# A change to a kernel

A Trainium2 kernel in raw Bass. Each change is traced through the code before it is run; then its result is given, and at the end why.

## The inputs

The reference program's inputs, by name, type and shape:

~~~text
x: float32 [128, 64, 1024]
itok_B_0_7: int32 [128]
itok_B_2182_4065: int32 [128]
itok_B_78_3631: int32 [128]
_lenS: int32 [128]
L0_cond_W_sess: float32 [8, 64, 128]
L0_cond_b_sess: float32 [8, 128]
L0_cond_W2: float32 [128, 64]
L0_cond_b2: float32 [64]
L1_cond_log_dt: float32 [64]
L1_cond_C: float32 [64, 64, 2]
L1_cond_log_A_real: float32 [64, 64]
L1_cond_A_imag: float32 [64, 64]
L1_cond_D: float32 [64]
~~~

## The kernel

This version passes the check below. Parts that the changes do not touch are left out, as marked.

~~~python
import math
from contextlib import ExitStack
import concourse.bass as bass
from concourse import mybir
ALU = mybir.AluOpType
ACT = mybir.ActivationFunctionType
AX_X = mybir.AxisListType.X
F32 = mybir.dt.float32
F16 = mybir.dt.float16
I32 = mybir.dt.int32
P = 128
SCALE = 256.0
UNSCALE = 1.0 / (SCALE * SCALE)
MAGIC = 12582912.0
TWO_PI_PARTS = (6.28125, 0.0019353071795864769)
LN2_PARTS = (0.693359375, -2.12194440054691e-04)
PI_BELOW = 3.1415925
def build_cond_residual(
    nc: bass.Bass,
    x: bass.AP,
    session_ids: bass.AP,
    seq_lens: bass.AP,
# ... lines 23 to 34 left out
):
    B, H, T = x.shape
    S, _, HID = W_sess.shape
    N = A_imag.shape[1]
    assert B == P and HID == P and 2 * H == P and 2 * N == P
    HALF = T // 2
    PAIRS = B // 2
    NB = T // P
    TA = TB = 32
    LOW, HIGH = 4, 8
    TIMES = 2 * (LOW + HIGH)
    assert TA * TB == T and HALF == 512 and LOW * HIGH == TA == TB
    KROW = T + P
    x1_dram = nc.dram_tensor("x1_scratch", (H, B, T), F32).ap()
    k_scratch = nc.dram_tensor("k_halves", (2, H, KROW), F16)
    k_dram = k_scratch.ap()
    NX = 8
    NS = 4
    NT = 4
    AHEAD = 2
    with ExitStack() as ctx:
        def sb(name, shape, dt):
            return ctx.enter_context(nc.sbuf_tensor(name, shape, dt))
        def sem(name):
            return ctx.enter_context(nc.semaphore(name))
        psum = ctx.enter_context(nc.psum_tensor("psum", [P, 8, HALF], F32))
        ident = sb("ident", [P, P], F32)
        iota_t = sb("iota_t", [P, T], F32)
        chan_of_part = sb("chan_of_part", [P, 1], F32)
        part_index = sb("part_index", [P, 1], F32)
# ... lines 65 to 87 left out
        zeros16 = sb("zeros16", [H, P], F16)
# ... lines 89 to 100 left out
        low = sb("low", [P, 4, H, LOW], F32)
        gmat = sb("gmat", [P, H, TA], F32)
        emat = sb("emat", [P, H, TB], F32)
        outer = sb("outer", [P, H, TA], F32)
        is_top = sb("is_top", [P, 1], F32)
        is_bottom = sb("is_bottom", [P, 1], F32)
        k_hi = sb("k_hi", [TA, H, TB], F16)
        k_lo = sb("k_lo", [TA, H, TB], F16)
        d_all = sb("d_all", [TA, H], F32)
        is_last = sb("is_last", [TA, 1], F32)
        d_last = sb("d_last", [TA, H], F32)
        xt = sb("xt", [P, NX, T], F32)
        xs = sb("xs", [P, NS, 2, T], F16)
        hid = sb("hid", [P, 2, 2, T], F32)
        tmp = sb("tmp", [P, T], F32)
        toep = sb("toep", [P, NT, 2, T], F16)
        u_hi = sb("u_hi", [P, 2, NB, P], F16)
        u_lo = sb("u_lo", [P, 2, NB, P], F16)
        ys = sb("ys", [P, 2, T], F32)
        s_ids = sem("s_ids")
        s_par = sem("s_par")
        s_wraw = sem("s_wraw")
        s_small = sem("s_small")
        s_iota = sem("s_iota")
        s_ident0 = sem("s_ident0")
# ... lines 126 to 139 left out
        s_inv = sem("s_inv")
        s_pool = sem("s_pool")
        s_parC = sem("s_parC")
        s_trig = sem("s_trig")
        s_gmat = sem("s_gmat")
        s_kmm = sem("s_kmm")
        s_ksplit = sem("s_ksplit")
        s_kstored = sem("s_kstored")
        x_loaded = [sem(f"x_loaded{n}") for n in range(NX)]
        x1_stored = [sem(f"x1_stored{n}") for n in range(NX)]
        scale_copied = sem("scale_copied")
        hi_by_act = [sem(f"hi_by_act{j}") for j in range(2)]
        hi_by_pool = sem("hi_by_pool")
# ... lines 153 to 161 left out
        u_hi_done = sem("u_hi_done")
        u_split = sem("u_split")
        conv_done = sem("conv_done")
        y_scaled = sem("y_scaled")
        out_ready = sem("out_ready")
        mask_ready = sem("mask_ready")
        act_passed = sem("act_passed")
        pool_passed = sem("pool_passed")
        dve_passed = sem("dve_passed")
        tmp_done = sem("tmp_done")
        def hid_banks(j):
            return psum[:, 2 * j:2 * j + 2, :]
        def mlp_banks(s):
            return psum[:, 4 + 2 * (s % 2):6 + 2 * (s % 2), :]
        def flat(banks):
            return banks.rearrange("p a n -> p (a n)")
        def turn_bank(q):
            return psum[:, q, :]
        def y_banks(h):
            return psum[:, 2 + 2 * (h % 2):4 + 2 * (h % 2), :].rearrange("p a n -> p (a n)")
        mask = psum[:, 6:8, :].rearrange("p a n -> p (a n)")
        small_col = {}
        def sm(name):
            if name not in small_col:
                small_col[name] = len(small_col)
            return small[:, small_col[name], :]
        kpsum = psum[0:TA, 4:8, :].rearrange("p a n -> p (a n)").rearrange("p (h b) -> p h b", b=TB)
        STEPS = PAIRS // NX
        K_STEP = 5
        RECIPROCAL_STEP = 1
        POOL_TURN = 3
        POOL_PAIR = POOL_TURN * NX
        CSTEPS = H // NX
        block = ctx.enter_context(nc.Block())
        @block.sync
        def _(sp):
            for ap, src in ((sid_i, session_ids), (cnt_i, channel_counts), (seq_i, seq_lens)):
                sp.dma_start(ap[:], src.partition_broadcast(P)).then_inc(s_ids, 16)
            sp.dma_start(len_i[:], conv_lens.rearrange("(b a) -> b a", a=1)).then_inc(s_ids, 16)
            for j in range(2):
                sp.dma_start(ws_raw[j * H:(j + 1) * H, :, :], W_sess.rearrange("s c d -> c s d")).then_inc(s_wraw, 16)
            def load_x(p, slot):
                sp.dma_start(xt[:, slot, :], x[bass.ds(2 * p, 2)].rearrange("b c t -> (b c) t")).then_inc(x_loaded[slot], 16)
            def store_x1(p, slot):
                for j in range(2):
                    sp.dma_start(x1_dram[:, bass.ds(2 * p + j, 1), :].rearrange("c b t -> (c b) t"),
                                 xt[j * H:(j + 1) * H, slot, :]).then_inc(x1_stored[slot], 16)
            def stage1_step(i, first, last):
                for s in range(NX):
                    p = i * NX + s
                    sp.wait_ge(x1_ready, p + 1)
                    store_x1(p, s)
                    if not (last and s > 0):
                        nxt = (s + NX - 1) % NX
                        if not (first and s == 0):
                            sp.wait_ge(x1_stored[nxt], 32 * (i + (1 if s > 0 else 0)))
                            load_x(p + NX - 1, nxt)
                    if last and 0 < s <= NT:
                        load_toeplitz(s - 1, s - 1)
            def store_kernel():
                sp.wait_ge(s_zeros, 1)
                sp.wait_ge(s_ksplit, 2)
                for half, src in enumerate((k_hi, k_lo)):
                    sp.dma_start(k_dram[half, :, 0:T].rearrange("h (a b) -> a h b", b=TB), src[:]).then_inc(s_kstored, 16)
                    sp.dma_start(k_dram[half, :, T:KROW], zeros16[:]).then_inc(s_kstored, 16)
            def load_toeplitz(h, slot):
                row = k_dram[:, bass.ds(h, 1), :]
                sp.dma_start(toep[:, slot % NT, :, :], bass.AP(k_scratch, row.offset, [[1, P], [H * KROW, 2], [1, T]])
                             ).then_inc(t_loaded[slot % NT], 16)
            for s in range(NX):
                load_x(s, s)
            stage1_step(0, True, False)
            with sp.Fori(1, K_STEP + 1) as i:
                stage1_step(i, False, False)
            store_kernel()
            with sp.Fori(K_STEP + 1, STEPS - 1) as i:
                stage1_step(i, False, False)
            sp.wait_ge(s_kstored, 64)
            stage1_step(STEPS - 1, False, True)
            def load_channel(h, slot):
                sp.dma_start(xt[:, slot, :], x1_dram[bass.ds(h, 1)].rearrange("a b t -> (a b) t")).then_inc(c_loaded[slot], 16)
            def store_out(h, slot):
                sp.dma_start(out[:, bass.ds(h, 1), :].rearrange("b a t -> (b a) t"), xt[:, slot, :]).then_inc(out_stored[slot], 16)
            def stage2_step(i, first, last):
                for s in range(NX):
                    h = i * NX + s
                    sp.wait_ge(out_ready, h + 1)
                    store_out(h, s)
                    if not (last and s > 0) and not (first and s == 0):
                        nxt = (s + NX - 1) % NX
                        sp.wait_ge(out_stored[nxt], 16 * (i + (1 if s > 0 else 0)))
                        load_channel(h + NX - 1, nxt)
                    if not (last and s + NT >= NX):
                        load_toeplitz(h + NT, s)
# ... lines 256 to 282 left out
            def link(ins):
                done[0] += 1
                ins.then_inc(s_pool, 1)
                pool.wait_ge(s_pool, done[0])
# ... lines 287 to 318 left out
            def over_times(v):
                return (v.unsqueeze(2).to_broadcast([P, H, TIMES]), times[:].unsqueeze(1).to_broadcast([P, H, TIMES]))
# ... lines 321 to 336 left out
            def over_high(dst, high):
                shape = [P, H, HIGH, LOW]
                spread_low = lambda t: t.unsqueeze(2).to_broadcast(shape)
                spread_high = lambda t: t[:, :, high].unsqueeze(3).to_broadcast(shape)
                split = lambda t: t.rearrange("p h (x y) -> p h x y", y=LOW)
                mul(split(dst), spread_low(u), spread_high(tab_c))
                link(mul(split(outer[:]), spread_low(v), spread_high(tab_im)))
                return add(dst, dst, outer[:])
# ... lines 345 to 391 left out
            def copy_scales(i):
                nc.gpsimd.tensor_copy(scale_now[:], channel_scale[:, bass.ds(i * NX, NX)]).then_inc(scale_copied, 1)
            def split_hi(i, s):
                p = i * NX + s
                pool.wait_ge(x_loaded[s], 16 * (i + 1))
                pool.wait_ge(h_ready, 2 * (p - NS) + 2)
                if s == 0:
                    pool.wait_ge(scale_copied, i - POOL_TURN + 1)
                pool.sem_inc(pool_passed, 1)
                nc.gpsimd.tensor_scalar(xs[H:P, s % NS, 1, :], xt[H:P, s, :], scale_now[H:P, s:s + 1], 1.0,
                                        ALU.mult, ALU.mult).then_inc(hi_by_pool, 1)
            def step(i, first):
                if not first:
                    pool.wait_ge(hi_by_pool, NX * i - POOL_PAIR)
                copy_scales(i)
                for s in range(NX):
                    split_hi(i, s)
# ... lines 409 to 412 left out
        def _(act):
            act.dma_start(bs_sb[:], b_sess).then_inc(s_small, 16)
            for ap, src in ((par[:, 0:N], log_A_real), (par[:, N:2 * N], A_imag),
                            (par[:, 2 * N:4 * N], C.rearrange("h n z -> h (n z)")), (ex[:, 0, :], log_dt.partition_broadcast(P))):
                act.dma_start(ap, src).then_inc(s_par, 16)
            act.dma_start(w2_sb[:], W2).then_inc(s_small, 16)
            for j in range(2):
                act.dma_start(b2_col[j * H:(j + 1) * H, :], b2.rearrange("(s a) -> s a", a=1)).then_inc(s_small, 16)
            act.dma_start(d_all[:], D.partition_broadcast(TA)).then_inc(s_small, 16)
            def split_hi(i, s, j, first):
                p = i * NX + s
                q = slice(j * H, (j + 1) * H)
                act.wait_ge(x_loaded[s], 16 * (i + 1))
                if not (first and s < NS):
                    act.wait_ge(h_ready, 2 * (p - NS) + 2)
                act.sem_inc(act_passed, 1)
                nc.scalar.activation(xs[q, s % NS, j, :], xt[q, s, :], ACT.Copy,
                                     scale=channel_scale[q, bass.ds(p, 1)]).then_inc(hi_by_act[j], 1)
            def step(i, first, last):
                for s in range(NX):
                    p = i * NX + s
                    for j in range(2):
                        act.wait_ge(h_ready, 2 * p + j + 1)
                        if j == 0 and not (first and s < 2):
                            act.wait_ge(o_ready, p - 1)
                        act.sem_inc(act_passed, 1)
                        nc.scalar.activation(hid[:, s % 2, j, :], flat(hid_banks(j)), ACT.Gelu,
                                             bias=bias_all[:, bass.ds(2 * p + j, 1)],
                                             scale=UNSCALE).then_inc(gelu_done, 1)
                        over, slot = divmod(s + AHEAD + 1, NX)
                        static = isinstance(i, int)
                        if not (last and over) and (j == 0 or static and p + AHEAD + 1 < POOL_PAIR):
                            split_hi(i + over, slot, j, first and not over)
# ... lines 446 to 448 left out
            for s in range(AHEAD + 1):
                for j in range(2):
                    split_hi(0, s, j, True)
            act.wait_ge(s_bias, 1)
            step(0, True, False)
            act.wait_ge(s_re, 1)
            nc.scalar.activation(sm("t_step"), sm("re"), ACT.Tanh, scale=0.5).then_inc(s_trig, 1)
            act.wait_ge(s_tables, 1)
            nc.scalar.activation(tab_re[:], tab_re[:], ACT.Exp).then_inc(s_trig, 1)
            one = LOW - 2
            nc.scalar.activation(sm("sin_half"), tab_im[:, :, one], ACT.Sin, scale=0.5).then_inc(s_trig, 1)
            nc.scalar.activation(sm("sin"), tab_im[:, :, one], ACT.Sin).then_inc(s_trig, 1)
            nc.scalar.activation(tab_c[:], tab_im[:], ACT.Sin, scale=0.5).then_inc(s_trig, 1)
            act.wait_ge(s_trig, 5)
            nc.scalar.activation(tab_im[:], tab_im[:], ACT.Sin).then_inc(s_trig, 1)
            for i in range(1, POOL_TURN):
                step(i, False, False)
            with act.Fori(POOL_TURN, STEPS - 1) as i:
                step(i, False, False)
            step(STEPS - 1, False, True)
            def split_hi(i, s, first):
                h = i * NX + s
                for q in range(2):
                    act.wait_ge(turned, 2 * h + q + 1)
                    if q == 0 and not (first and s < 2):
                        act.wait_ge(conv_done, h - 1)
                    nc.scalar.activation(u_hi[:, s % 2, q * (NB // 2):(q + 1) * (NB // 2), :].rearrange("p k b -> p (k b)"),
                                         turn_bank(q), ACT.Copy, scale=SCALE).then_inc(u_hi_done, 1)
            def unscale(h, s, first):
                act.wait_ge(conv_done, h + 1)
                if not (first and s < 2):
                    act.wait_ge(out_ready, h - 1)
                y = y_banks(s)
                nc.scalar.activation(ys[:, s % 2, :], bass.AP(y.tensor, y.offset + T - 1, [y.ap[0], [-1, T]]), ACT.Copy, scale=UNSCALE).then_inc(y_scaled, 1)
            def step2(i, first, last):
                for s in range(NX):
                    if s < NX - 1:
                        split_hi(i, s + 1, first)
                    elif not last:
                        split_hi(i + 1, 0, False)
                    unscale(i * NX + s, s, first)
            split_hi(0, 0, True)
            step2(0, True, False)
            with act.Fori(1, CSTEPS - 1) as i:
                step2(i, False, False)
            step2(CSTEPS - 1, False, True)
        @block.vector
        def _(dve):
            chain = [0]
            def link(ins):
                chain[0] += 1
                ins.then_inc(s_chain, 1)
                dve.wait_ge(s_chain, chain[0])
            V = nc.vector
            V.memset(zeros16[:], 0.0).then_inc(s_zeros, 1)
            dve.wait_ge(s_par, 64)
            c_parts = par[:, 2 * N:4 * N].rearrange("h (n z) -> h n z", z=2)
            for k, v in enumerate((par[:, 0:N], par[:, N:2 * N], c_parts[:, :, 0], c_parts[:, :, 1])):
                ins = V.tensor_copy(par2[:, k], v.unsqueeze(1).to_broadcast([H, 2, N]))
            ins.then_inc(s_par2, 1)
            dve.wait_ge(s_iota, 6)
            V.tensor_scalar(is_bottom[:], part_index[:], float(N), None, ALU.is_ge)
            V.tensor_scalar(is_top[:], part_index[:], float(N), None, ALU.is_lt)
            V.tensor_scalar(is_last[:], part_index[0:TA, :], float(TA - 1), None, ALU.is_equal)
            dve.wait_ge(s_parT, 1)
            V.tensor_copy(parT[:], psum[:, 6, 0:4 * H].rearrange("p (k h) -> p k h", k=4)).then_inc(s_parC, 1)
            dve.wait_ge(s_ids, 64)
            V.tensor_copy(chan_of_part[0:H, :], part_index[0:H, :])
            V.tensor_scalar(chan_of_part[H:P, :], part_index[H:P, :], float(-H), None, ALU.add)
            V.tensor_copy(sid_f[:], sid_i[:])
# ... lines 519 to 525 left out
            link(V.tensor_copy(seq_min_i[:], seq_min[:, 0:1]))
            V.tensor_scalar(onehot[:], sid_f[0:S, :], part_index[0:S, 0:1], None, ALU.is_equal).then_inc(s_onehot, 1)
            V.tensor_scalar(w_offset_f[:], sid_f[0:1, :], float(S - 1), 0.0, ALU.min, ALU.max)
            link(V.tensor_scalar(live[:], cnt_f[:], chan_of_part[:, 0:1], SCALE, ALU.is_gt, ALU.mult))
            V.tensor_scalar(w_offset[:], w_offset_f[:], 2.0 * HID, None, ALU.mult).then_inc(s_offset, 1)
            for j in range(2):
                q = slice(j * H, (j + 1) * H)
                ins = V.tensor_copy(channel_scale[q, :], live[q, :].rearrange("p (n j) -> p n j", j=2)[:, :, j])
            ins.then_inc(s_scale, 1)
            dve.wait_ge(s_wraw, 32)
            link(V.tensor_scalar(w_tab[:, :, 0, :], ws_raw[:], SCALE, None, ALU.mult))
            V.scalar_tensor_tensor(out=w_tab[:, :, 1, :], in0=ws_raw[:], scalar=SCALE, in1=w_tab[:, :, 0, :],
                                   op0=ALU.mult, op1=ALU.subtract).then_inc(s_wsplit, 1)
            dve.wait_ge(s_biasmm, 1)
            V.tensor_copy(bias_all[:], psum[:, 7, 0:B]).then_inc(s_bias, 1)
            def reciprocals():
                dve.wait_ge(s_abs2, 1)
                dve.wait_ge(s_trig, 1)
                link(V.tensor_scalar(sm("one_minus_t"), sm("t_step"), -1.0, 1.0, ALU.mult, ALU.add))
                V.reciprocal(sm("inv"), sm("abs2"))
                V.reciprocal(sm("inv_t"), sm("one_minus_t")).then_inc(s_inv, 1)
            def split_kernel():
                dve.wait_ge(s_small, 80)
                link(V.tensor_scalar(d_last[:], d_all[:], 1.0, is_last[:, 0:1], ALU.add, ALU.mult))
                dve.wait_ge(s_kmm, 1)
                link(V.tensor_tensor(kpsum[:, :, TB - 1], kpsum[:, :, TB - 1], d_last[:], ALU.add))
                V.tensor_scalar(k_hi[:], kpsum, SCALE, None, ALU.mult).then_inc(s_ksplit, 1)
                dve.wait_ge(s_ksplit, 1)
                V.scalar_tensor_tensor(out=k_lo[:].rearrange("p h b -> p (h b)"), in0=kpsum.rearrange("p h b -> p (h b)"),
                                       scalar=SCALE, in1=k_hi[:].rearrange("p h b -> p (h b)"),
                                       op0=ALU.mult, op1=ALU.subtract).then_inc(s_ksplit, 1)
            def split_lo(i, s, by_pool):
                p = i * NX + s
                for j in range(2):
                    q = slice(j * H, (j + 1) * H)
                    other = slice((1 - j) * H, (2 - j) * H)
                    if j == 1 and by_pool:
                        dve.wait_ge(hi_by_pool, p - POOL_PAIR + 1)
                    else:
                        dve.wait_ge(hi_by_act[j], p + 1)
                    V.scalar_tensor_tensor(out=xs[other, s % NS, j, :], in0=xt[q, s, :],
                                           scalar=channel_scale[q, bass.ds(p, 1)],
                                           in1=xs[q, s % NS, j, :], op0=ALU.mult, op1=ALU.subtract).then_inc(x_split, 1)
            def add_mlp(i, s, masked):
                p = i * NX + s
                dve.wait_ge(o_ready, p + 1)
                if not masked:
                    V.scalar_tensor_tensor(out=xt[:, s, :], in0=flat(mlp_banks(s)), scalar=b2_col[:, 0:1],
# ... lines 574 to 580 left out
                V.scalar_tensor_tensor(out=tmp[:], in0=iota_t[:], scalar=seq_pair[:, bass.ds(p, 1)],
                                       in1=tmp[:], op0=ALU.is_lt, op1=ALU.mult).then_inc(tmp_done, 1)
                dve.wait_ge(tmp_done, 2 * p + 2)
                V.tensor_tensor(xt[:, s, :], xt[:, s, :], tmp[:], ALU.add).then_inc(x1_ready, 1)
            def step(i, last, masked):
                for s in range(NX):
                    over, slot = divmod(s + AHEAD, NX)
                    if not (last and over):
                        split_lo(i + over, slot, not isinstance(i, int) or i + over >= POOL_TURN)
                    add_mlp(i, s, masked)
            def stage1(masked):
                for s in range(AHEAD):
                    split_lo(0, s, False)
                for i in range(RECIPROCAL_STEP):
                    step(i, False, masked)
                reciprocals()
                for i in range(RECIPROCAL_STEP, K_STEP):
                    step(i, False, masked)
                split_kernel()
                with dve.Fori(K_STEP, STEPS - 1) as i:
                    step(i, False, masked)
                step(STEPS - 1, True, masked)
            shortest = dve.value_load(seq_min_i[0:1, 0:1])
            before = chain[0]
            with dve.If(shortest < T):
                stage1(True)
            chain[0] = before
            with dve.Else():
                stage1(False)
            dve.wait_ge(x1_ready, PAIRS)
            V.tensor_scalar(mask, iota_t[:], len_f[:, 0:1], None, ALU.is_lt).then_inc(mask_ready, 1)
            dve.wait_ge(mask_ready, 1)
            def split_u(i, s):
                h = i * NX + s
                for q in range(2):
                    blocks = slice(q * (NB // 2), (q + 1) * (NB // 2))
                    dve.wait_ge(u_hi_done, 2 * h + q + 1)
                    V.scalar_tensor_tensor(out=u_lo[:, s % 2, blocks, :].rearrange("p k b -> p (k b)"),
                                           in0=turn_bank(q), scalar=SCALE,
                                           in1=u_hi[:, s % 2, blocks, :].rearrange("p k b -> p (k b)"),
                                           op0=ALU.mult, op1=ALU.subtract).then_inc(u_split, 1)
            def finish(h, s):
                dve.wait_ge(y_scaled, h + 1)
                dve.sem_inc(dve_passed, 1)
                V.copy_predicated(xt[:, s, :], mask.bitcast(I32), ys[:, s % 2, :]).then_inc(out_ready, 1)
            def step2(i, last):
                for s in range(NX):
                    if s < NX - 1:
                        split_u(i, s + 1)
                    elif not last:
                        split_u(i + 1, 0)
                    finish(i * NX + s, s)
            split_u(0, 0)
            with dve.Fori(0, CSTEPS - 1) as i:
                step2(i, False)
            step2(CSTEPS - 1, True)
        @block.tensor
        def _(pe):
            M = nc.tensor.matmul
            pe.wait_ge(s_par2, 1)
            pe.wait_ge(s_ident, 1)
            for k in range(4):
                ins = nc.tensor.transpose(psum[:, 6, k * H:(k + 1) * H], par2[:, k].rearrange("h a n -> h (a n)"),
                                          ident[0:H, 0:H])
            ins.then_inc(s_parT, 1)
            pe.wait_ge(s_small, 80)
            pe.wait_ge(s_onehot, 1)
            M(psum[:, 7, 0:B], bs_sb[:], onehot[:], start=True, stop=True).then_inc(s_biasmm, 1)
            w_flat = w_tab[:].rearrange("p s h d -> p (s h d)")
            def offsets(i):
                _, values = nc.values_load_multi_w_load_instructions(
                    w_offset[0:1, bass.ds(i * 2 * NX, 2 * NX)], engines=[mybir.EngineType.PE],
                    min_val=0, max_val=(S - 1) * 2 * HID,
                    skip_runtime_bounds_check_because="w_offset is clamped to the table where it is made")
                return values
            def hidden(i, s, j, first, at):
                p = i * NX + s
                pe.wait_ge(x_split, 2 * p + j + 1)
                if not (first and s == 0):
                    pe.wait_ge(gelu_done, 2 * (p - 1) + j + 1)
                for bank in range(2):
                    cols = slice(bank * HALF, (bank + 1) * HALF)
                    for half in range(2):
                        ins = M(hid_banks(j)[:, bank, :], w_flat[:, bass.ds(at[2 * s + j] + half * HID, HID)],
                                xs[:, s % NS, j, cols], start=(half == 0), stop=(half == 1))
                ins.then_inc(h_ready, 1)
            def output(p, s, first):
                pe.wait_ge(gelu_done, 2 * p + 2)
                if not first:
                    pe.wait_ge(x1_ready, p - 1)
                for bank in range(2):
                    for j in range(2):
                        ins = M(mlp_banks(s)[j * H:(j + 1) * H, bank, :], w2_sb[:],
                                hid[:, s % 2, j, bank * HALF:(bank + 1) * HALF], start=True, stop=True)
                ins.then_inc(o_ready, 1)
            def step(i, first, behind_kernel):
                at = offsets(i)
                for s in range(NX):
                    for j in range(2):
                        hidden(i, s, j, first, at)
                    if s == 1 and behind_kernel:
                        pe.wait_ge(s_ksplit, 2)
                    if not (s == 0 and (first or behind_kernel)):
                        output(i * NX + s - 1, (s - 1) % NX, first and s < 3)
            pe.wait_ge(s_offset, 1)
            pe.wait_ge(s_wsplit, 1)
            step(0, True, False)
            with pe.Fori(1, K_STEP) as i:
                step(i, False, False)
            output(K_STEP * NX - 1, NX - 1, False)
            pe.wait_ge(s_gmat, 1)
            pe.wait_ge(x1_ready, K_STEP * NX)
            for h in range(H):
                ins = M(kpsum[:, h, :], gmat[:, h, :], emat[:, h, :], start=True, stop=True)
            ins.then_inc(s_kmm, 1)
            step(K_STEP, False, True)
            with pe.Fori(K_STEP + 1, STEPS) as i:
                step(i, False, False)
            output(PAIRS - 1, NX - 1, False)
            def turn(i, s, first):
                h = i * NX + s
                pe.wait_ge(c_loaded[s], 16 * (i + 1))
                for q in range(2):
                    if not (first and s == 0):
                        pe.wait_ge(u_split, 2 * (h - 1) + q + 1)
                    for b in range(NB // 2):
                        k = q * (NB // 2) + b
                        ins = nc.tensor.transpose(turn_bank(q)[:, b * P:(b + 1) * P], xt[:, s, k * P:(k + 1) * P], ident[:])
                    ins.then_inc(turned, 1)
            def conv(i, s, first):
                h = i * NX + s
                pe.wait_ge(t_loaded[s % NT], 16 * (i * (NX // NT) + s // NT + 1))
                pe.wait_ge(u_split, 2 * h + 2)
                if not (first and s < 2):
                    pe.wait_ge(y_scaled, h - 1)
                y = y_banks(s)
                for k in range(NB):
                    for u, half in ((u_hi, 0), (u_hi, 1), (u_lo, 0)):
                        for bank in range(2):
                            begin, end = bank * HALF, min(T - k * P, (bank + 1) * HALF)
                            if begin >= end:
                                continue
                            ins = M(y[:, begin:end], u[:, s % 2, k, :], toep[:, s % NT, half, k * P + begin:k * P + end],
                                    start=(k == 0 and u is u_hi and half == 0),
                                    stop=(k == NB - 1 - bank * NB // 2 and u is u_lo))
                ins.then_inc(conv_done, 1)
            def step2(i, first, last):
                for s in range(NX):
                    if s < NX - 1:
                        turn(i, s + 1, first)
                    elif not last:
                        turn(i + 1, 0, False)
                    conv(i, s, first)
            pe.wait_ge(x1_ready, PAIRS)
            pe.wait_ge(mask_ready, 1)
            turn(0, 0, True)
            step2(0, True, False)
            with pe.Fori(1, CSTEPS - 1) as i:
                step2(i, False, False)
            step2(CSTEPS - 1, False, True)
_INS = ['x', 'itok_B_0_7', 'itok_B_2182_4065', 'itok_B_78_3631', '_lenS', 'L0_cond_W_sess', 'L0_cond_b_sess',
        'L0_cond_W2', 'L0_cond_b2', 'L1_cond_log_dt', 'L1_cond_C', 'L1_cond_log_A_real', 'L1_cond_A_imag', 'L1_cond_D']
_OUTS = [((128, 64, 1024), 'float32')]
def kernel(**inputs):
# ... lines 745 to 750 left out
    for name in _INS:
        a = _np.ascontiguousarray(inputs[name])
        arrays[f"in_{name}_dram"] = a
        args.append(nc.dram_tensor(f"in_{name}_dram", a.shape, _mybir.dt.from_np(a.dtype), kind="ExternalInput").ap())
    for i, (shape, dtype) in enumerate(_OUTS):
        dt = _mybir.dt.from_np(_np.dtype(dtype))
        args.append(nc.dram_tensor(f"out_{i}_dram", shape, dt, kind="ExternalOutput").ap())
# ... lines 758 to 762 left out
~~~

## The check

Each version is built for the chip and then run in the instruction-level simulator with its race detector on. The run must end, and the outputs must be finite and agree with the reference within bounds. A version can fail by a data race, a semaphore race, a deadlock, NaN or inf, wrong values, a read of memory that it has not written, or a refusal by the build. The simulator fills memory that was never written with NaN and refuses most reads of bytes that still belong to an earlier tile. The race detector takes semaphore waits and drains, with what follows from them, as order. Queue order serves between TensorE's matmuls and transposes, except in the row-tile case below; on another engine it does not order a compute instruction's write after an earlier compute instruction's read, whatever the distance. It also counts as data races, when nothing orders them, two engines on one PSUM bank and 32-partition quadrant, reads included; two matmuls from different row tiles of one tiling mode into one bank and quadrant; and two Pool instructions in which different Q7 cores both read or both write the same 16 partitions, the cores being counted from each operand's start partition. A wait on an engine's compute instruction covers its earlier compute instructions. Most reads of SBUF or PSUM bytes last written under another tensor's name are refused, padding included.

## Change 1, to the kernel above

~~~diff
--- before.py
+++ after.py
@@ -44,10 +44,14 @@
     LOW, HIGH = 4, 8
     TIMES = 2 * (LOW + HIGH)
     assert TA * TB == T and HALF == 512 and LOW * HIGH == TA == TB
-    KROW = T + P
+    Q = T // 4
+    K_COLS = T - Q
+    TW = 2 * K_COLS
+    KROW = TW + P
     x1_dram = nc.dram_tensor("x1_scratch", (H, B, T), F32).ap()
+    k_dram = nc.dram_tensor("k_bounce", (H, T), F32).ap()
     k_scratch = nc.dram_tensor("k_halves", (2, H, KROW), F16)
-    k_dram = k_scratch.ap()
+    halves_dram = k_scratch.ap()
     NX = 8
     NS = 4
     NT = 4
@@ -104,19 +108,23 @@
         outer = sb("outer", [P, H, TA], F32)
         is_top = sb("is_top", [P, 1], F32)
         is_bottom = sb("is_bottom", [P, 1], F32)
-        k_hi = sb("k_hi", [TA, H, TB], F16)
-        k_lo = sb("k_lo", [TA, H, TB], F16)
-        d_all = sb("d_all", [TA, H], F32)
-        is_last = sb("is_last", [TA, 1], F32)
-        d_last = sb("d_last", [TA, H], F32)
+        k_raw = sb("k_raw", [TA, H, TB], F32)
+        k_early = sb("k_early", [H, K_COLS], F32)
+        k_rows = sb("k_rows", [H, 2, K_COLS], F32)
+        k_hi = sb("k_hi", [H, 2, K_COLS], F16)
+        k_lo = sb("k_lo", [H, 2, K_COLS], F16)
+        d_col = sb("d_col", [H, 1], F32)
         xt = sb("xt", [P, NX, T], F32)
         xs = sb("xs", [P, NS, 2, T], F16)
         hid = sb("hid", [P, 2, 2, T], F32)
         tmp = sb("tmp", [P, T], F32)
-        toep = sb("toep", [P, NT, 2, T], F16)
-        u_hi = sb("u_hi", [P, 2, NB, P], F16)
-        u_lo = sb("u_lo", [P, 2, NB, P], F16)
-        ys = sb("ys", [P, 2, T], F32)
+        toep = sb("toep", [P, NT, 2, TW], F16)
+        u_hi = xs[:, 0, :, :].rearrange("p s (k b) -> p s k b", b=P)
+        u_lo = xs[:, 1, :, :].rearrange("p s (k b) -> p s k b", b=P)
+        v_hi = xs[:, 2, :, 0:Q]
+        v_lo = xs[:, 3, :, 0:Q]
+        v32 = hid[:, 1, :, 0:Q]
+        ys = hid[:, 0, :, :]
         s_ids = sem("s_ids")
         s_par = sem("s_par")
         s_wraw = sem("s_wraw")
@@ -143,6 +151,9 @@
         s_trig = sem("s_trig")
         s_gmat = sem("s_gmat")
         s_kmm = sem("s_kmm")
+        s_kraw = sem("s_kraw")
+        s_kbounce = sem("s_kbounce")
+        s_krow = sem("s_krow")
         s_ksplit = sem("s_ksplit")
         s_kstored = sem("s_kstored")
         x_loaded = [sem(f"x_loaded{n}") for n in range(NX)]
@@ -165,6 +176,11 @@
         y_scaled = sem("y_scaled")
         out_ready = sem("out_ready")
         mask_ready = sem("mask_ready")
+        u1_copied = sem("u1_copied")
+        v_made = sem("v_made")
+        v_hi_done = sem("v_hi_done")
+        v_split = sem("v_split")
+        combined = sem("combined")
         act_passed = sem("act_passed")
         pool_passed = sem("pool_passed")
         dve_passed = sem("dve_passed")
@@ -179,7 +195,9 @@
             return psum[:, q, :]
         def y_banks(h):
             return psum[:, 2 + 2 * (h % 2):4 + 2 * (h % 2), :].rearrange("p a n -> p (a n)")
-        mask = psum[:, 6:8, :].rearrange("p a n -> p (a n)")
+        def v_bank(h):
+            return psum[:, 6 + h % 2, 0:Q]
+        mask = iota_t[:]
         small_col = {}
         def sm(name):
             if name not in small_col:
@@ -187,9 +205,10 @@
             return small[:, small_col[name], :]
         kpsum = psum[0:TA, 4:8, :].rearrange("p a n -> p (a n)").rearrange("p (h b) -> p h b", b=TB)
         STEPS = PAIRS // NX
-        K_STEP = 5
+        K_STEP = 4
         RECIPROCAL_STEP = 1
         POOL_TURN = 3
+        SPLIT_STEP = 5
         POOL_PAIR = POOL_TURN * NX
         CSTEPS = H // NX
         block = ctx.enter_context(nc.Block())
@@ -206,8 +225,10 @@
                 for j in range(2):
                     sp.dma_start(x1_dram[:, bass.ds(2 * p + j, 1), :].rearrange("c b t -> (c b) t"),
                                  xt[j * H:(j + 1) * H, slot, :]).then_inc(x1_stored[slot], 16)
-            def stage1_step(i, first, last):
+            def stage1_step(i, first, last, midway=None):
                 for s in range(NX):
+                    if midway and s == NX // 2:
+                        midway()
                     p = i * NX + s
                     sp.wait_ge(x1_ready, p + 1)
                     store_x1(p, s)
@@ -218,23 +239,32 @@
                             load_x(p + NX - 1, nxt)
                     if last and 0 < s <= NT:
                         load_toeplitz(s - 1, s - 1)
+            def turn_kernel():
+                sp.wait_ge(s_kraw, 1)
+                sp.dma_start(k_dram.rearrange("h (a b) -> a h b", b=TB), k_raw[:]).then_inc(s_kbounce, 16)
+                sp.wait_ge(s_kbounce, 16)
+                sp.dma_start(k_early[:], k_dram[:, 0:K_COLS]).then_inc(s_krow, 16)
+                sp.dma_start(k_rows[:, 1, :], k_dram[:, Q:T]).then_inc(s_krow, 16)
             def store_kernel():
                 sp.wait_ge(s_zeros, 1)
                 sp.wait_ge(s_ksplit, 2)
                 for half, src in enumerate((k_hi, k_lo)):
-                    sp.dma_start(k_dram[half, :, 0:T].rearrange("h (a b) -> a h b", b=TB), src[:]).then_inc(s_kstored, 16)
-                    sp.dma_start(k_dram[half, :, T:KROW], zeros16[:]).then_inc(s_kstored, 16)
+                    sp.dma_start(halves_dram[half, :, 0:TW], src[:].rearrange("h a n -> h (a n)")).then_inc(s_kstored, 16)
+                    sp.dma_start(halves_dram[half, :, TW:KROW], zeros16[:]).then_inc(s_kstored, 16)
             def load_toeplitz(h, slot):
-                row = k_dram[:, bass.ds(h, 1), :]
-                sp.dma_start(toep[:, slot % NT, :, :], bass.AP(k_scratch, row.offset, [[1, P], [H * KROW, 2], [1, T]])
+                row = halves_dram[:, bass.ds(h, 1), :]
+                sp.dma_start(toep[:, slot % NT, :, :], bass.AP(k_scratch, row.offset, [[1, P], [H * KROW, 2], [1, TW]])
                              ).then_inc(t_loaded[slot % NT], 16)
             for s in range(NX):
                 load_x(s, s)
             stage1_step(0, True, False)
-            with sp.Fori(1, K_STEP + 1) as i:
+            with sp.Fori(1, K_STEP) as i:
+                stage1_step(i, False, False)
+            stage1_step(K_STEP, False, False, midway=turn_kernel)
+            for i in range(K_STEP + 1, SPLIT_STEP + 1):
                 stage1_step(i, False, False)
             store_kernel()
-            with sp.Fori(K_STEP + 1, STEPS - 1) as i:
+            for i in range(SPLIT_STEP + 1, STEPS - 1):
                 stage1_step(i, False, False)
             sp.wait_ge(s_kstored, 64)
             stage1_step(STEPS - 1, False, True)
@@ -418,7 +448,7 @@
             act.dma_start(w2_sb[:], W2).then_inc(s_small, 16)
             for j in range(2):
                 act.dma_start(b2_col[j * H:(j + 1) * H, :], b2.rearrange("(s a) -> s a", a=1)).then_inc(s_small, 16)
-            act.dma_start(d_all[:], D.partition_broadcast(TA)).then_inc(s_small, 16)
+            act.dma_start(d_col[:], D.rearrange("(s a) -> s a", a=1)).then_inc(s_small, 16)
             def split_hi(i, s, j, first):
                 p = i * NX + s
                 q = slice(j * H, (j + 1) * H)
@@ -463,7 +493,11 @@
             nc.scalar.activation(tab_im[:], tab_im[:], ACT.Sin).then_inc(s_trig, 1)
             for i in range(1, POOL_TURN):
                 step(i, False, False)
-            with act.Fori(POOL_TURN, STEPS - 1) as i:
+            for i in range(POOL_TURN, K_STEP):
+                step(i, False, False)
+            act.wait_ge(s_kmm, 1)
+            nc.scalar.activation(k_raw[:], kpsum, ACT.Copy).then_inc(s_kraw, 1)
+            with act.Fori(K_STEP, STEPS - 1) as i:
                 step(i, False, False)
             step(STEPS - 1, False, True)
             def split_hi(i, s, first):
@@ -474,20 +508,25 @@
                         act.wait_ge(conv_done, h - 1)
                     nc.scalar.activation(u_hi[:, s % 2, q * (NB // 2):(q + 1) * (NB // 2), :].rearrange("p k b -> p (k b)"),
                                          turn_bank(q), ACT.Copy, scale=SCALE).then_inc(u_hi_done, 1)
+                    if q == 0:
+                        nc.scalar.activation(v32[:, s % 2, :], turn_bank(0)[:, Q:2 * Q], ACT.Copy).then_inc(u1_copied, 1)
+                act.wait_ge(v_made, h + 1)
+                nc.scalar.activation(v_hi[:, s % 2, :], v32[:, s % 2, :], ACT.Copy, scale=SCALE).then_inc(v_hi_done, 1)
             def unscale(h, s, first):
                 act.wait_ge(conv_done, h + 1)
                 if not (first and s < 2):
                     act.wait_ge(out_ready, h - 1)
                 y = y_banks(s)
-                nc.scalar.activation(ys[:, s % 2, :], bass.AP(y.tensor, y.offset + T - 1, [y.ap[0], [-1, T]]), ACT.Copy, scale=UNSCALE).then_inc(y_scaled, 1)
+                nc.scalar.activation(ys[:, s % 2, :], bass.AP(y.tensor, y.offset + T - 1, [y.ap[0], [-1, T]]), ACT.Copy,
+                                     scale=UNSCALE).then_inc(y_scaled, 1)
             def step2(i, first, last):
                 for s in range(NX):
-                    if s < NX - 1:
-                        split_hi(i, s + 1, first)
-                    elif not last:
-                        split_hi(i + 1, 0, False)
+                    over, slot = divmod(s + 2, NX)
+                    if not (last and over):
+                        split_hi(i + over, slot, first and not over)
                     unscale(i * NX + s, s, first)
             split_hi(0, 0, True)
+            split_hi(0, 1, True)
             step2(0, True, False)
             with act.Fori(1, CSTEPS - 1) as i:
                 step2(i, False, False)
@@ -509,7 +548,6 @@
             dve.wait_ge(s_iota, 6)
             V.tensor_scalar(is_bottom[:], part_index[:], float(N), None, ALU.is_ge)
             V.tensor_scalar(is_top[:], part_index[:], float(N), None, ALU.is_lt)
-            V.tensor_scalar(is_last[:], part_index[0:TA, :], float(TA - 1), None, ALU.is_equal)
             dve.wait_ge(s_parT, 1)
             V.tensor_copy(parT[:], psum[:, 6, 0:4 * H].rearrange("p (k h) -> p k h", k=4)).then_inc(s_parC, 1)
             dve.wait_ge(s_ids, 64)
@@ -546,13 +584,15 @@
                 V.reciprocal(sm("inv_t"), sm("one_minus_t")).then_inc(s_inv, 1)
             def split_kernel():
                 dve.wait_ge(s_small, 80)
-                link(V.tensor_scalar(d_last[:], d_all[:], 1.0, is_last[:, 0:1], ALU.add, ALU.mult))
-                dve.wait_ge(s_kmm, 1)
-                link(V.tensor_tensor(kpsum[:, :, TB - 1], kpsum[:, :, TB - 1], d_last[:], ALU.add))
-                V.tensor_scalar(k_hi[:], kpsum, SCALE, None, ALU.mult).then_inc(s_ksplit, 1)
+                dve.wait_ge(s_krow, 32)
+                last = k_rows[:, 1, K_COLS - 1:K_COLS]
+                link(V.tensor_tensor(k_rows[:, 0, :], k_rows[:, 1, :], k_early[:], ALU.add))
+                link(V.scalar_tensor_tensor(out=last, in0=d_col[:], scalar=1.0, in1=last, op0=ALU.add, op1=ALU.add))
+                rows = k_rows[:].rearrange("h a n -> h (a n)")
+                V.tensor_scalar(k_hi[:].rearrange("h a n -> h (a n)"), rows, SCALE, None, ALU.mult).then_inc(s_ksplit, 1)
                 dve.wait_ge(s_ksplit, 1)
-                V.scalar_tensor_tensor(out=k_lo[:].rearrange("p h b -> p (h b)"), in0=kpsum.rearrange("p h b -> p (h b)"),
-                                       scalar=SCALE, in1=k_hi[:].rearrange("p h b -> p (h b)"),
+                V.scalar_tensor_tensor(out=k_lo[:].rearrange("h a n -> h (a n)"), in0=rows, scalar=SCALE,
+                                       in1=k_hi[:].rearrange("h a n -> h (a n)"),
                                        op0=ALU.mult, op1=ALU.subtract).then_inc(s_ksplit, 1)
             def split_lo(i, s, by_pool):
                 p = i * NX + s
@@ -594,10 +634,10 @@
                 for i in range(RECIPROCAL_STEP):
                     step(i, False, masked)
                 reciprocals()
-                for i in range(RECIPROCAL_STEP, K_STEP):
+                for i in range(RECIPROCAL_STEP, SPLIT_STEP):
                     step(i, False, masked)
                 split_kernel()
-                with dve.Fori(K_STEP, STEPS - 1) as i:
+                with dve.Fori(SPLIT_STEP, STEPS - 1) as i:
                     step(i, False, masked)
                 step(STEPS - 1, True, masked)
             shortest = dve.value_load(seq_min_i[0:1, 0:1])
@@ -614,23 +654,40 @@
                 h = i * NX + s
                 for q in range(2):
                     blocks = slice(q * (NB // 2), (q + 1) * (NB // 2))
-                    dve.wait_ge(u_hi_done, 2 * h + q + 1)
+                    if q == 0:
+                        dve.wait_ge(u1_copied, h + 1)
+                    else:
+                        dve.wait_ge(u_hi_done, 2 * h + 2)
                     V.scalar_tensor_tensor(out=u_lo[:, s % 2, blocks, :].rearrange("p k b -> p (k b)"),
                                            in0=turn_bank(q), scalar=SCALE,
                                            in1=u_hi[:, s % 2, blocks, :].rearrange("p k b -> p (k b)"),
                                            op0=ALU.mult, op1=ALU.subtract).then_inc(u_split, 1)
+                    if q == 0:
+                        V.tensor_tensor(v32[:, s % 2, :], turn_bank(0)[:, 0:Q], v32[:, s % 2, :],
+                                        ALU.subtract).then_inc(v_made, 1)
+                dve.wait_ge(v_hi_done, h + 1)
+                V.scalar_tensor_tensor(out=v_lo[:, s % 2, :], in0=v32[:, s % 2, :], scalar=SCALE, in1=v_hi[:, s % 2, :],
+                                       op0=ALU.mult, op1=ALU.subtract).then_inc(v_split, 1)
             def finish(h, s):
                 dve.wait_ge(y_scaled, h + 1)
+                dve.sem_inc(dve_passed, 1)
+                v = v_bank(s)
+                backwards = bass.AP(v.tensor, v.offset + Q - 1, [v.ap[0], [-1, Q]])
+                third, last = (ys[:, s % 2, n * Q:(n + 1) * Q] for n in (2, 3))
+                V.scalar_tensor_tensor(out=third, in0=backwards, scalar=UNSCALE, in1=third, op0=ALU.mult, op1=ALU.add)
+                V.scalar_tensor_tensor(out=last, in0=backwards, scalar=-UNSCALE, in1=last,
+                                       op0=ALU.mult, op1=ALU.add).then_inc(combined, 1)
+                dve.wait_ge(combined, h + 1)
                 dve.sem_inc(dve_passed, 1)
                 V.copy_predicated(xt[:, s, :], mask.bitcast(I32), ys[:, s % 2, :]).then_inc(out_ready, 1)
             def step2(i, last):
                 for s in range(NX):
-                    if s < NX - 1:
-                        split_u(i, s + 1)
-                    elif not last:
-                        split_u(i + 1, 0)
+                    over, slot = divmod(s + 2, NX)
+                    if not (last and over):
+                        split_u(i + over, slot)
                     finish(i * NX + s, s)
             split_u(0, 0)
+            split_u(0, 1)
             with dve.Fori(0, CSTEPS - 1) as i:
                 step2(i, False)
             step2(CSTEPS - 1, True)
@@ -679,7 +736,7 @@
                     for j in range(2):
                         hidden(i, s, j, first, at)
                     if s == 1 and behind_kernel:
-                        pe.wait_ge(s_ksplit, 2)
+                        pe.wait_ge(s_kraw, 1)
                     if not (s == 0 and (first or behind_kernel)):
                         output(i * NX + s - 1, (s - 1) % NX, first and s < 3)
             pe.wait_ge(s_offset, 1)
@@ -702,7 +759,10 @@
                 pe.wait_ge(c_loaded[s], 16 * (i + 1))
                 for q in range(2):
                     if not (first and s == 0):
-                        pe.wait_ge(u_split, 2 * (h - 1) + q + 1)
+                        if q == 0:
+                            pe.wait_ge(v_made, h)
+                        else:
+                            pe.wait_ge(u_split, 2 * h)
                     for b in range(NB // 2):
                         k = q * (NB // 2) + b
                         ins = nc.tensor.transpose(turn_bank(q)[:, b * P:(b + 1) * P], xt[:, s, k * P:(k + 1) * P], ident[:])
@@ -712,17 +772,30 @@
                 pe.wait_ge(t_loaded[s % NT], 16 * (i * (NX // NT) + s // NT + 1))
                 pe.wait_ge(u_split, 2 * h + 2)
                 if not (first and s < 2):
-                    pe.wait_ge(y_scaled, h - 1)
+                    pe.wait_ge(combined, h - 1)
                 y = y_banks(s)
-                for k in range(NB):
-                    for u, half in ((u_hi, 0), (u_hi, 1), (u_lo, 0)):
-                        for bank in range(2):
-                            begin, end = bank * HALF, min(T - k * P, (bank + 1) * HALF)
-                            if begin >= end:
-                                continue
-                            ins = M(y[:, begin:end], u[:, s % 2, k, :], toep[:, s % NT, half, k * P + begin:k * P + end],
-                                    start=(k == 0 and u is u_hi and half == 0),
-                                    stop=(k == NB - 1 - bank * NB // 2 and u is u_lo))
+                half_blocks = NB // 2
+                own = lambda half, begin, end: toep[:, s % NT, half, K_COLS + begin - Q:K_COLS + end - Q]
+                summed = lambda half, begin, end: toep[:, s % NT, half, begin - Q:end - Q]
+                def products(out_cols, stationary, table, begin, start, stop):
+                    width = out_cols.shape[-1]
+                    for n, (u, half) in enumerate(((0, 0), (0, 1), (1, 0))):
+                        ins = M(out_cols, stationary[u], table(half, begin, begin + width),
+                                start=start and n == 0, stop=stop and n == 2)
+                    return ins
+                for k in (half_blocks, 0, 1, 2, 3, 5, 6, 7):
+                    u = (u_hi[:, s % 2, k, :], u_lo[:, s % 2, k, :])
+                    r = k % half_blocks
+                    at = 0 if k >= half_blocks else HALF
+                    products(y[:, at:at + HALF - r * P], u, own, HALF + r * P, r == 0, r == half_blocks - 1)
+                    if k < half_blocks // 2:
+                        products(y[:, 0:Q], u, summed, Q + k * P, False, False)
+                    elif k < half_blocks:
+                        products(y[:, Q:2 * Q], u, summed, Q + k * P, False, False)
+                pe.wait_ge(v_split, h + 1)
+                for m in range(Q // P):
+                    v = tuple(t[:, s % 2, m * P:(m + 1) * P] for t in (v_hi, v_lo))
+                    ins = products(v_bank(s), v, own, Q + m * P, m == 0, m == Q // P - 1)
                 ins.then_inc(conv_done, 1)
             def step2(i, first, last):
                 for s in range(NX):
@@ -732,7 +805,6 @@
                         turn(i + 1, 0, False)
                     conv(i, s, first)
             pe.wait_ge(x1_ready, PAIRS)
-            pe.wait_ge(mask_ready, 1)
             turn(0, 0, True)
             step2(0, True, False)
             with pe.Fori(1, CSTEPS - 1) as i:
~~~

### Trace

1. Hunks in order.
- Constants: Q=256, K_COLS=768, TW=1536, KROW=1664; new DRAM `k_bounce` (64,1024); `halves_dram`.
- SBUF: `k_raw`, `k_early`, `k_rows`, `d_col` new; `k_hi`/`k_lo` now [64,2,768]; `toep` width 1536; `u_*`, `v_hi`, `v_lo` alias `xs`; `ys`, `v32` alias `hid`.
- Eight new semaphores.
- `v_bank(h)` = PSUM bank 6+h%2; `mask` moves to `iota_t`; K_STEP=4, SPLIT_STEP=5.
- SP: `turn_kernel` midway in step 4, `store_kernel` after step 5, wider Toeplitz loads.
- ACT: `d_col` load; `k_raw` copy from `kpsum`; stage-2 `split_hi` writes `v32`, `v_hi`; lookahead goes from 1 to 2 channels.
- DVE: `split_kernel` on SBUF rows; `split_u` makes `v32`, `v_lo`; `finish` reads `v_bank`; lookahead 2.
- PE: waits on `s_kraw`, `v_made`, `combined`, `v_split`; new `conv`; `pe.wait_ge(mask_ready, 1)` removed.

2. SBUF space, bytes per partition. Added: `k_raw` 8192, `k_early` 3072, `k_rows` 6144, `d_col` 4, `toep` 24576−16384=8192. Removed: `k_hi`/`k_lo` 2×1024, `d_all`/`is_last`/`d_last` 516, `u_hi`/`u_lo` 8192, `ys` 8192. Net about +6.6 KiB. The total cannot be formed because allocations in lines 65 to 100 are left out.

3. Does the `k_raw` copy deadlock or collide on banks 4 to 7? ACT runs steps through i=3, giving `gelu_done`=64, and `split_hi` ahead to pair 34, which needs `h_ready` ≥ 62. PE's `output(31)` needs `gelu_done` ≥ 64, met; `x1_ready` ≥ 32 follows from DVE `add_mlp(31)`, whose preceding `split_lo(33)` needs `hi_by_act[0]` ≥ 34, already issued. The kernel matmuls raise `s_kmm`; ACT copies. DVE's last read of the mlp banks is ordered through `pe.wait_ge(x1_ready, K_STEP * NX)` and `s_kmm`. The next write, `output(32)` at s==1, follows `pe.wait_ge(s_kraw, 1)`. PE's `hidden(33, j)` precedes that wait and needs `gelu_done` ≥ 65, which ACT gives after the copy; the copy needs only `s_kmm`, so there is no cycle. With i=3 now static, `p + AHEAD + 1 < POOL_PAIR` is 27<24, false, as in the former loop.

4. Bounce. `turn_kernel` runs before pair 36: wait `s_kraw`, store, `sp.wait_ge(s_kbounce, 16)`, two loads on `s_krow`; DVE waits for the full 32. DVE reaches `split_kernel` after pair 39, and SP reaches the midway point after `x1_ready` ≥ 36, so it is reachable. In `split_kernel` the first `link` covers the read of `k_rows[:, 1, :]` before `last` is rewritten. `store_kernel` waits `s_ksplit` ≥ 2, and the loads follow `sp.wait_ge(s_kstored, 64)`. Toeplitz read: largest index 127+1535=1662 < 1664, in bounds and written.

5. Mask in `iota_t`. The in-place write follows `dve.wait_ge(x1_ready, PAIRS)`, which covers DVE's earlier reads of `iota_t`. PE first touches banks 6, 7 in `conv(0)`, after `pe.wait_ge(x1_ready, PAIRS)`, so the removed wait on `mask_ready` leaves no PSUM hazard.

6. Aliases. ACT's stage-2 writes to `xs` and `hid` follow `turned`, raised by PE after all its stage-1 matmuls, which covers PE's reads; PE's wait on `x1_ready` covers DVE. Names are unchanged, so no stale-name read arises.

7. Deadlock under lookahead 2? PE order: turn(0), turn(1), conv(0), turn(2), conv(1). ACT order: split_hi(0), split_hi(1), split_hi(2), unscale(0). DVE order: split_u(0), (1), (2), finish(0). split_hi(2) needs `turned` ≥ 5 and 6 from turn(2), which follows conv(0). conv(0) needs `u_split` ≥ 2, `v_split` ≥ 1, from split_u(0). turn(2) needs `v_made` ≥ 2, `u_split` ≥ 4, from split_u(1), and `c_loaded[2]`. conv(2) needs `combined` ≥ 1 from finish(0), needing unscale(0), which follows split_hi(2) only. Middle trip: split_hi(h+2) needs turn(h+2), after conv(h), which needs finish(h−2); available. Channel h+2 is loaded after `out_ready` ≥ h−4. Last trip: slots stop at channel 63. No cycle among printed lines.

8. Turn bank 0. ACT reads it twice (`u_hi`, then `v32`), raises `u1_copied`; DVE waits `u1_copied` ≥ h+1, then reads twice; PE's next write waits `v_made` ≥ h. ACT's next read follows `turned`. Bank 1: `u_hi_done` ≥ 2h+2, then `u_split` ≥ 2h for the next turn. Each engine has the bank alone.

9. `v32` slot s%2. ACT overwrites it for h+2 after `act.wait_ge(conv_done, h - 1)`, which for channel h+2 means conv(h) is complete; conv(h) waited `v_split` ≥ h+1, covering DVE's `v_lo` read, and that waited `v_hi_done` ≥ h+1, covering ACT's own read. For s=2 of the first trip `first and s < 2` is false, so the wait stands. `v_hi` follows `v_made`. `u_lo` and `v_lo` writes on DVE follow `u1_copied`, hence conv(h). Closed through those chains.

10. `finish`. DVE reads `v_bank(s)` after `y_scaled` ≥ h+1, which follows `conv_done`. The two instructions write disjoint quarters of `ys`, each with one PSUM input. PE's reuse of y banks and `v_bank` waits `combined` ≥ h−1, which follows `y_scaled`. ACT's rewrite of `ys` waits `out_ready` ≥ h−1. `xt` slot s was read by turn(h), before conv(h).

11. Accumulation bits. The Trainium skill, "PSUM — Partial Sum Buffer", states that a start clears the bits of the whole bank on the 32-partition quadrants that the matmul writes, here all of them. Bank 0 of y: k=4 comes first with start and writes 0:512; later matmuls there have no start. Bank 1: k=0 starts, 512 wide. `v_bank` starts at m=0. Bank 0's stop is on k=7, its last write. One start per bank holds.

12. Values. With u[k][p]=x[128k+p], the old column c read kr[128k+p+c], zero from index 1024, output reversed. `own` index i is kr[i] for i ≥ 256, with zeros after 1024 (row position 1536). `summed` at `begin` reads position j=begin−256, value kr[j+256]+kr[j].
- Columns 512:1024, k=0..3: `own` at 512+128k: correct.
- Columns 0:512, k=4..7: begin 512+128r=128k: correct.
- Remaining k=0..3 into columns 0:512. Let U0=x[0:256], U1=x[256:512], A, B, C the blocks at offsets 0, 256, 512. Needed: Y0=U0·A+U1·B, Y1=U0·B+U1·C.
- Computed: Y0 gets U0·(A+B) (k=0,1: j=128k). Y1 gets U1·(B+C): k=2 gives j=256, kr[512+..]+kr[256+..]. V=(U0−U1)·B, from `own` at 256+128m.
- Y0=U0(A+B)−V=U0·A+U1·B; Y1=U1(B+C)+V=U0·B+U1·C.
- After reversal columns 0:256 are `last` (−UNSCALE) and 256:512 are `third` (+UNSCALE), with V reversed. Signs match.

13. Edges. Largest `summed` position: 384+127+255=766 < 768, so no run into `own`. The D+1 term goes on kr[1023], added after the sum; the sum uses kr up to 766+256=1022, so the missing term at position 767 is never read. V reads kr up to 766. Width check for k=4: columns 1024 to 1536, in range. `v32` is unscaled and split by SCALE, matching UNSCALE.

14. Weighing. No race, cycle or index error appears in the printed lines; `add_mlp`, `kernel` and SP's stage-2 tail are partly left out. The riskiest new access is ACT's overwrite of `v32` while DVE reads it for `v_lo`, closed by `act.wait_ge(conv_done, h - 1)` through `pe.wait_ge(v_split, h + 1)`. The open points are the SBUF total after +6.6 KiB and the semaphore count, neither formable here. The forecast is a pass.

Verdict before the run: it passes the check (chance of passing: 72 in 100).

### Result

The version passed the check.

## Why change 1 passed

A near version failed with a data race:

~~~text
PsumBankConflict: PSUM bank conflict (core 0): DVE READ(psum) and the earlier Activation READ(psum) both use PSUM bank 0, partitions 0-31, and nothing orders them: the earlier instruction is Activation instruction #235 and engine DVE is only synchronized with Activation instructions through #234.
Prior Instruction I-1893 : ACT Activation out=[dt.float32@hid_set+2048:[[4096, 128], [1, 256]]] in=[dt.float32@psum_set+256:[[4096, 128], [1, 256]], 0, 1, 0] func=ActivationFunctionType.Copy  update:S[u1_copied]++1
[cut]
~~~

From that version to this one:

~~~diff
--- before.py
+++ after.py
@@ -655,5 +655,8 @@
                 for q in range(2):
                     blocks = slice(q * (NB // 2), (q + 1) * (NB // 2))
-                    dve.wait_ge(u_hi_done, 2 * h + q + 1)
+                    if q == 0:
+                        dve.wait_ge(u1_copied, h + 1)
+                    else:
+                        dve.wait_ge(u_hi_done, 2 * h + 2)
                     V.scalar_tensor_tensor(out=u_lo[:, s % 2, blocks, :].rearrange("p k b -> p (k b)"),
                                            in0=turn_bank(q), scalar=SCALE,
@@ -661,5 +664,4 @@
                                            op0=ALU.mult, op1=ALU.subtract).then_inc(u_split, 1)
                     if q == 0:
-                        dve.wait_ge(u1_copied, h + 1)
                         V.tensor_tensor(v32[:, s % 2, :], turn_bank(0)[:, 0:Q], v32[:, s % 2, :],
                                         ALU.subtract).then_inc(v_made, 1)
~~~

The weakest place is turn bank 0. ScalarE now reads it twice per channel: the `u_hi` copy, then `v32[:, s % 2, :]` from `turn_bank(0)[:, Q:2 * Q]`, which raises `u1_copied`. VectorE also reads it twice. The line that keeps them apart is `dve.wait_ge(u1_copied, h + 1)`, placed before the `u_lo` instruction for `q == 0`.

The near version had `dve.wait_ge(u_hi_done, 2 * h + q + 1)` there and waited on `u1_copied` only before the subtraction. The message names the ScalarE side: I-1893, a Copy from PSUM offset 256 (Q) to `hid` offset 2048 (`hid[:, 1, 0]`), updating `u1_copied`. It is Activation #235, and DVE was synchronized through #234, likely the `u_hi` copy. The DVE instruction is cut off, but the repair moves the `u1_copied` wait across one DVE instruction only, the `u_lo` read of `turn_bank(0)`.

The rule comes from the message and from the Trainium skill, "PSUM — Partial Sum Buffer", which agree: two engines may not be on one bank and quadrant at once, even if both only read. The original kernel was safe with the `u_hi_done` wait because ScalarE read that bank once per channel. TensorE's next write is held by `pe.wait_ge(v_made, h)`. A chip run of either version: not run.

The trace in hindsight. The forecast was right. Step 8 decided it: it placed DVE's reads of bank 0 after `u1_copied` ≥ h+1, the order the near version lacked. Step 14 ranked the `v32` overwrite as riskiest instead; the demonstrated fault lay in bank 0.

Step 5 is false in "PE first touches banks 6, 7 in `conv(0)`": `conv(0)` writes bank 6 only, bank 7 comes in `conv(1)`, and `mlp_banks` uses both in stage 1. Its conclusion stands through `pe.wait_ge(x1_ready, PAIRS)`. Step 2's net is slightly off, and step 14 repeats it: its own figures give 25604 − 18948 = 6656 bytes, which is 6.5 KiB and not 6.6 KiB.

Steps 2, 5 and 7 rested partly on left-out lines (allocations, other users of `iota_t`, SP's stage-2 tail). The pass settles SBUF space and semaphore count for the build, and values for the simulator.

To carry over. When a change adds a second read of a PSUM bank on one engine, check that the other engine's first access to that bank and quadrant, even a read, is behind a wait that covers the last read and not only the first.
